# A change to a kernel

A Trainium2 kernel in raw Bass. Each change is traced through the code before it is run; then its result is given, and at the end why.

## The inputs

The reference program's inputs, by name, type and shape:

~~~text
x: float32 [128, 64, 128]
ctx_1024: float32 [128, 64, 128]
mask_1x1xSxS2_ik0: int32 [1, 1, 64, 64]
L0_attn_W_in: float32 [128, 512]
L0_attn_conv_w: float32 [4, 1, 256]
L0_attn_conv_b: float32 [256]
L0_attn_W_x: float32 [256, 96]
L0_attn_W_dt: float32 [64, 256]
L0_attn_b_dt: float32 [256]
L0_attn_A_log: float32 [256, 16]
L0_attn_D: float32 [256]
L0_attn_W_out: float32 [256, 128]
L0_xattn_Wq: float32 [128, 128]
L0_xattn_bq: float32 [128]
L0_xattn_Wk: float32 [128, 128]
L0_xattn_bk: float32 [128]
L0_xattn_Wv: float32 [128, 128]
L0_xattn_bv: float32 [128]
L0_xattn_Wo: float32 [128, 128]
L0_xattn_bo: float32 [128]
L0_ffn_weight: float32 [128, 128]
L0_ffn_aux_weight1: float32 [128, 128]
L0_ffn_aux_weight2: float32 [128, 128]
L0_ffn_bias: float32 [128]
~~~

## The kernel

This version passes the check below. Parts that the changes do not touch are left out, as marked.

~~~python
import numpy as np
import concourse.bass as bass
from concourse import mybir
from contextlib import ExitStack
def decoder_layer(nc, t, out_dram):
    F32, BF16, I32 = mybir.dt.float32, mybir.dt.bfloat16, mybir.dt.int32
    ALU, ACT, AX = mybir.AluOpType, mybir.ActivationFunctionType, mybir.AxisListType
    B, S, D = t["x"].shape
    P = 128
    NB = 8
    R = NB * S
    G = B // NB
    NP = R // P
    CH = t["L0_attn_W_out"].shape[0]
    NH2 = CH // P
    NS = t["L0_attn_A_log"].shape[1]
    KC = t["L0_attn_conv_w"].shape[0]
    DTR = t["L0_attn_W_dt"].shape[0]
    SSP = DTR + 2 * NS
    H = 16
    HD = D // H
    HP = H // 2
    NU = 2 * NP
    SP_ = KC - 1 + S
    VW = HD + 1
# ... lines 26 to 28 left out
    N4, C32 = 4, 32
    NQ = NS // N4
    NG = CH // C32
    STEPS = NQ * NG // 2
    HALF = STEPS // NH2
# ... lines 34 to 75 stand in the diff
        return (k * (STEPS // 2) + n // 2) % NST * 2 + n % 2
# ... lines 77 to 87 stand in the diff
        bank = bank_of(name, k)
        return before(k, bank) + [j[0] for j in jobs(k, bank)].index(name) + 1
    def read_before(name, bank, k):
        order = [j[0] for j in jobs(k)]
        return before(k, bank) + sum(j[1] == bank for j in jobs(k)[:order.index(name)])
    def added(eng, k, pair):
        if pair == 7:
            eng.wait_ge(work_ready, ready("y1", k + 1))
        elif pair == 3:
            eng.wait_ge(work_ready, ready("y0", k))
        else:
            eng.wait_ge(y_added, k * 6 + (pair if pair > 3 else pair + 1))
    def wait(eng, semaphore, value):
        if value > 0:
            eng.wait_ge(semaphore, value)
    ctx = ExitStack()
    with ctx:
        def sb(name, shape, dt=F32):
            return ctx.enter_context(nc.sbuf_tensor(name, shape, dt))
        def sem(name):
# ... lines 108 to 114 stand in the diff
        brows = sb("brows", [SSP, R], BF16)
        mhalf = sb("mhalf", [P, 2, NP])
        maski = sb("maski", [P, S], I32)
        maskneg = sb("maskneg", [P, S], BF16)
        w_in = sb("w_in", [P, 2 * CH])
        w_conv = sb("w_conv", [P, KC, CH])
        w_x = sb("w_x", [P, NH2, SSP])
# ... lines 122 to 136 left out
        kT = sb("kT", [P, NB, S])
        k_bd = sb("k_bd", [P, NB, HP, S])
        v_bd = sb("v_bd", [P, NB, HP, 2 * VW])
        th = sb("th", [P, NH2, R])
        h = sb("h", [P, 2, NH2, R])
        sg = sb("sg", [P, NH2, R])
        ssp = sb("ssp", [SSP + 1, 2, R])
        dt = sb("dt", [P, NH2, R])
        u = sb("u", [P, NH2, R])
# ... lines 146 to 152 stand in the diff
        yg = sb("yg", [P, NH2, R])
        x_res = sb("x_res", [P, NP, D])
        stats = sb("stats", [P, 3, NP, 6])
        mv = sb("mv", [P, 3, NP, 2])
        rstd = sb("rstd", [P, 4, 3, NP])
        eps = sb("eps", [P, 2, NP])
        zero = sb("zero", [P, 2, NP])
# ... lines 160 to 162 left out
        qT = sb("qT", [P, R])
        nmax = sb("nmax", [P, 2, H])
        pr = sb("pr", [P, 2, 2, R])
# ... lines 166 to 174 left out
        ps = ctx.enter_context(nc.psum_tensor("ps", [P, 8, 512], F32))
        da = ps[:, DA_BANK:DA_BANK + 2, :]
        bc_rows = nc.dram_tensor("bc_rows", [2, 2 * NS, R], F32, kind="Internal").ap()
        dt_rows = nc.dram_tensor("dt_rows", [2, NH2, P, R], F32, kind="Internal").ap()
        u_rows = nc.dram_tensor("u_rows", [2, NH2, P, R], F32, kind="Internal").ap()
        taps_in, bias_in, ssp_in, consts_in = sem("taps_in"), sem("bias_in"), sem("ssp_in"), sem("consts_in")
        x_loaded, ctx_loaded, xres_loaded = sem("x_loaded"), sem("ctx_loaded"), sem("xres_loaded")
        kbd_loaded = sem("kbd_loaded")
# ... lines 183 to 189 stand in the diff
        stored = sem("stored")
# ... lines 191 to 204 stand in the diff
        max_ready = sem("max_ready")
        scanned = sem("scanned")
        cs_ready = sem("cs_ready")
        ln_stats = [sem(f"ln{i}_stats") for i in range(3)]
        u_ready = sem("u_ready")
        dbu_ready = sem("dbu_ready")
        cs_pool = sem("cs_pool")
        ln_pow = [sem(f"ln{i}_pow") for i in range(3)]
        rstd_ready = [sem(f"ln{i}_rstd") for i in range(3)]
        r3_ready = sem("r3_ready")
# ... lines 215 to 222 left out
        def _(sp):
# ... lines 224 to 244 left out
            with nc.allow_non_contiguous_dma(reason="channels of small vectors go to the partitions"):
                for dst, src in for_taps:
                    sp.dma_start(dst, src).then_inc(taps_in, 16)
                sp.dma_start(x_in[:, :, :], x_rows[0]).then_inc(x_loaded, 16)
                sp.dma_start(brow[:, 0:CH], row(t["L0_attn_conv_b"], SSP)).then_inc(bias_in, 16)
                for dst, src in for_ssp:
                    sp.dma_start(dst, src).then_inc(ssp_in, 16)
                for dst, src in loads:
                    sp.dma_start(dst, src).then_inc(consts_in, 16)
            sp.dma_start(ctx_in[:, :, :], ctx_rows[0]).then_inc(ctx_loaded, 16)
            def spread_states(dst, first, group, loaded):
                for i in range(N4):
                    sp.dma_start(dst[i * C32:(i + 1) * C32, :],
                                 bc_rows[group % 2, first + i:first + i + 1, :].to_broadcast([C32, R])
                                 ).then_inc(loaded, 16)
            def spread_channels(dst, rows, group, half, loaded, blocks=slice(0, N4)):
                src = rows[group % 2, half].rearrange("(j c) r -> c j r", c=C32)[:, blocks, :]
# ... lines 262 to 273 stand in the diff
                                 kT[hh * HD:(hh + 1) * HD, :, :]).then_inc(kbd_loaded, 16)
            for k in range(-2, G + 3):
                kk = kinds(k)
                nxt = (k + 1) % 2
                if "S" in kk:
# ... lines 279 to 292 stand in the diff
                        load_keys(first)
                if "S" in kk:
                    wait(sp, exp_ready, k * STEPS * 2)
                    sp.wait_ge(dt_stored[1], (k + 1) * 16)
# ... lines 297 to 302 stand in the diff
                if "A" in kk:
                    sp.wait_ge(bank_read[bank_of("ssp", k)], read("ssp", k))
                    sp.dma_start(bc_rows[nxt], ssp[DTR:SSP, nxt, :]).then_inc(bc_stored, 16)
                if "V" in kk and k < G:
                    sp.wait_ge(o_ready, k - 2)
                    sp.dma_start(out_rows[k - 3], o[:, :, :]).then_inc(stored, 16)
                if k == -1:
                    sp.wait_ge(bank_read[bank_of("dt0", k)], read("dt0", k))
# ... lines 311 to 316 left out
                    spread_channels(dt_rep, dt_rows, 0, 0, dt_begun, slice(0, 2))
                    sp.wait_ge(u_stored[0], 16)
                    spread_channels(u_rep, u_rows, 0, 0, u_begun, slice(0, 2))
                    spread_channels(dt_rep, dt_rows, 0, 0, dt_loaded[0], slice(2, N4))
# ... lines 321 to 326 stand in the diff
                    sp.dma_start(u_rows[nxt, 1], u[:, 1, :]).then_inc(u_stored[1], 16)
                elif "A" in kk:
                    for c in range(NH2):
                        sp.wait_ge(bank_read[bank_of(f"dt{c}", k)], read(f"dt{c}", k))
# ... lines 331 to 333 left out
                    wait(sp, exp_ready, (k * STEPS + HALF) * 2)
                    sp.wait_ge(dt_stored[0], (k + 2) * 16)
                    spread_channels(dt_rep, dt_rows, k + 1, 0, dt_loaded[0])
                    wait(sp, dbu_ready, k * STEPS + HALF + 2)
                    sp.wait_ge(bc_stored, (k + 2) * 16)
                    spread_states(b_rep[:, 0, :], 0, k + 1, b_loaded[0])
                    sp.wait_ge(u_stored[0], (k + 2) * 16)
                    spread_channels(u_rep, u_rows, k + 1, 0, u_loaded[0])
                    sp.wait_ge(u_ready, (k + 1) * NH2 + 2)
                    sp.dma_start(u_rows[nxt, 1], u[:, 1, :]).then_inc(u_stored[1], 16)
# ... lines 344 to 349 stand in the diff
                if "V" in kk and k >= G:
                    sp.wait_ge(o_ready, k - 2)
                    sp.dma_start(out_rows[k - 3], o[:, :, :]).then_inc(stored, 16)
            sp.wait_ge(stored, (G + 1) * 16)
        @block.tensor
        def _(pe):
            mm = nc.tensor.matmul
            pe.wait_ge(pool_const, POOL_IDENT)
            def attention_weights():
                pe.wait_ge(consts_in, N_CONSTS * 16)
                pe.wait_ge(bank_read[bank_of("dt0", -1)], read("dt0", -1))
                pe.wait_ge(bank_read[bank_of("dt1", -1)], read("dt1", -1))
                for i in range(6):
                    last = nc.tensor.transpose(ps[:, 4 + i // 4, (i % 4) * P:(i % 4 + 1) * P], wraw[:, i, :], ident[:, :])
                last.then_inc(pe_const, 1)
# ... lines 365 to 367 left out
                mm(ps[:, 6, 0:D], fT[:, 1, :], wraw[:, 6, :], start=True, stop=True).then_inc(pe_const, 1)
                pe.wait_ge(act_const, 7)
                mm(ps[:, 7, 0:D], fT[:, 0, :], f_aux, start=True, stop=True).then_inc(pe_const, 1)
                pe.wait_ge(act_const, ACT_CONSTS)
                pe.wait_ge(dve_const, DVE_CONSTS)
            def iteration(k, par):
                kk = kinds(k)
                nxt = 1 - par
                def job(name):
                    wait(pe, bank_read[bank_of(name, k)], read(name, k) - 1)
                    return ps[:, bank_of(name, k), :]
                def wait_read(name):
                    pe.wait_ge(bank_read[bank_of(name, k)], read(name, k))
                def transposes(bank, src):
                    for i in range(NP):
                        last = nc.tensor.transpose(bank[:, i * P:(i + 1) * P], src[:, i, :], ident[:, :])
                    last.then_inc(work_ready, 1)
                def rows_times(bank, lhsT, weights, bias, residual=None):
                    mm(bank, ones_b[:, 0:P], brows[:, bias:bias + D].unsqueeze(1).to_broadcast([SSP, NP, D]),
                       start=True, stop=False, skip_group_check=True)
                    if residual is not None:
                        rows_of(bank, residual)
                    for i in range(NP):
                        last = mm(bank[:, i * D:(i + 1) * D], lhsT[:, i * P:(i + 1) * P], weights,
                                  start=False, stop=True, skip_group_check=True)
                    last.then_inc(work_ready, 1)
# ... lines 394 to 406 stand in the diff
                        mm(banks[c], identb[:, :], maskneg[:, :].unsqueeze(1).to_broadcast([P, H // 2, S]),
                           start=True, stop=False, skip_group_check=True)
                    for b in range(2):
                        for c in range(2):
# ... lines 411 to 420 stand in the diff
                    last.then_inc(work_ready, 1)
                def weigh_values(i):
                    bank = job(f"pv{i}")
                    wait_read(f"pt{2 * i}")
                    wait_read(f"pt{2 * i + 1}")
                    for c in range(HP):
                        src = prT[:, (2 * i + c // 4) % 3, :]
                        for b in range(2):
                            last = mm(bank[b * S:(b + 1) * S, c * 2 * VW:(c + 1) * 2 * VW],
                                      src[:, (c % 4) * P + b * S:(c % 4) * P + (b + 1) * S],
                                      v_bd[:, 2 * i + b, c, :], start=True, stop=True, skip_group_check=True)
                    last.then_inc(work_ready, 1)
                def base_y(half):
                    wait(pe, bank_read[Y_BANK], read("y0", k) if half == 1 else before(k, Y_BANK) + (1 if "T" in kk else 0))
                    mm(ps[:, Y_BANK, :], skip[:, half, :], h[:, par, half, :], start=True, stop=False,
                       skip_group_check=True)
                def add_y(pair, group):
                    for n in (2 * pair, 2 * pair + 1):
                        half, q, first = step_of(n)
                        for c in range(2):
                            j = first % 4 + c
                            last = mm(ps[j * C32:(j + 1) * C32, Y_BANK, :], ysel[:, :],
# ... lines 443 to 445 left out
                def piece(name):
                    first = name[-1] == "-"
                    name = name.strip("-")
                    kind, c = (name[:-1], int(name[-1])) if name[-1].isdigit() else (name, 0)
# ... lines 450 to 470 left out
                    if kind == "ssp":
# ... lines 472 to 477 left out
                        for c in range(NH2):
                            last = mm(bank[0:SSP, :], w_x[:, c, :], h[:, nxt, c, :], start=c == 0, stop=c == NH2 - 1)
# ... lines 480 to 491 left out
                    if kind == "v":
                        bank = job(name)
                        for b in range(NB):
                            for e in range(2):
                                last = mm(bank[e * S:(e + 1) * S, b * HP * HD:(b + 1) * HP * HD],
# ... lines 497 to 499 left out
                        last.then_inc(work_ready, 1)
                    if kind == "outp":
# ... lines 502 to 504 left out
                        wait_read("y1")
                        for i in range(NP):
                            for c in range(NH2):
                                last = mm(bank[:, i * D:(i + 1) * D], yg[:, c, i * P:(i + 1) * P], w_out[:, c, :],
                                          start=False, stop=c == NH2 - 1, skip_group_check=True)
                        last.then_inc(work_ready, 1)
                    if kind == "x1tr":
                        bank = job(name)
                        wait_read("outp")
                        transposes(bank, x1[:, nxt, :, :])
                    if kind == "qT":
# ... lines 516 to 523 stand in the diff
                        weigh_values(c)
                    if kind == "atr":
                        bank = job(name)
                        wait_read("pv3")
                        transposes(bank, att)
                    if kind == "wo":
                        bank = job(name)
                        wait_read("atr")
                        rows_times(bank, attT, wT[:, 3, :], CH, x1[:, par, :, :])
                    if kind == "x2tr":
                        bank = job(name)
                        wait_read("wo")
                        transposes(bank, x2)
                    if kind == "ffn":
                        bank = job(name)
# ... lines 539 to 551 stand in the diff
                        else:
# ... lines 553 to 567 stand in the diff
                        if kind in kk:
                            piece(name)
                    if k == -1 and n == 8:
                        attention_weights()
# ... lines 572 to 575 left out
        def _(act):
            A = nc.scalar.activation
            nc.scalar.preload_act_table_set("exp_and_others")
            act.wait_ge(pool_const, POOL_XTP)
            def attention_weights():
                act.wait_ge(consts_in, N_CONSTS * 16)
                for i in range(N4):
                    rows = slice(i * C32, (i + 1) * C32)
                    A(a_rep[rows, :, :], a_all[rows, :, :].rearrange("p g (q i) -> p g q i", i=N4)[:, :, :, i],
                      ACT.Exp).then_inc(act_const, 1)
                act.wait_ge(pe_const, 1)
                A(wT[:, :, :], ps[:, 4, :].rearrange("p (i d) -> p i d", i=4), ACT.Copy).then_inc(act_const, 1)
                A(fT, ps[:, 5, 0:2 * D].rearrange("p (i d) -> p i d", i=2), ACT.Copy).then_inc(act_const, 1)
                act.wait_ge(pe_const, 2)
                A(f_aux, ps[:, 6, 0:D], ACT.Copy).then_inc(act_const, 1)
# ... lines 591 to 598 left out
            def iteration(k, par):
                kk = kinds(k)
                nxt = 1 - par
                def work(name):
                    act.wait_ge(work_ready, ready(name, k))
# ... lines 604 to 606 left out
                def copy(name, dst, func=ACT.Copy, **kw):
                    src = work(name)
                    if len(dst.shape) == 3:
                        src = src.rearrange("p (i d) -> p i d", i=dst.shape[1])
                    A(dst, src, func, **kw).then_inc(bank_read[bank_of(name, k)], 1)
                def exp_da(n):
                    half, q, first = step_of(n)
                    if k == 0 and n == 0:
                        act.wait_ge(dt_begun, N4 * 16)
                    elif n % HALF == 0 or k == 0 and n == 1:
                        act.wait_ge(dt_loaded[half], (k + 1) * N4 * 16)
                    for c in range(2):
# ... lines 619 to 624 stand in the diff
                    elif group < G - 3:
                        act.wait_ge(rstd_ready[1], group + 2)
                    else:
                        act.wait_ge(rstd_ready[2], group - (G - 3) + 1)
                    for i in range(NP):
                        last = A(dst[:, i, :], src[:, i, :], ACT.Identity, bias=rstd[:, 3, w, i:i + 1],
# ... lines 631 to 639 stand in the diff
                            pair = (j - 3) // 2
                            act.wait_ge(work_ready, ready(f"pv{pair}", k - 1 if i == 3 else k))
                        copy(f"pt{j}", prT[:, j % 3, :])
                def tanh_conv0(it):
                    act.wait_ge(work_ready, ready("conv0", it))
                    A(th[:, 0, :], ps[:, bank_of("conv0", it), :], ACT.Tanh).then_inc(th_ready[0], 1)
# ... lines 646 to 650 left out
                def step_sizes():
                    wait(act, u_ready, (k + 1) * NH2)
                    for c in range(NH2):
                        wait(act, dt_stored[c], (k + 1) * 16)
                        A(dt[:, c, :], work(f"dt{c}"), ACT.Softplus).then_inc(bank_read[bank_of(f"dt{c}", k)], 1)
                def pieces_a(m):
                    if m == 3:
                        A(th[:, 1, :], work("conv1"), ACT.Tanh).then_inc(th_ready[1], 1)
                    if m == 5:
                        act.wait_ge(work_ready, ready("ssp", k))
                        A(ssp[0:SSP, nxt, :], ps[0:SSP, bank_of("ssp", k), :],
                          ACT.Copy).then_inc(bank_read[bank_of("ssp", k)], 1)
# ... lines 663 to 673 left out
                def copy_values():
                    v_new = work("v")
                    for e in range(2):
                        half = slice(e * S, (e + 1) * S)
                        last = A(v_bd[half, :, :, e * VW:e * VW + HD],
# ... lines 679 to 748 left out
                if k == 0:
                    act.wait_ge(dve_const, DVE_CONSTS)
                for m in range(STEPS):
                    if k == -1 and m == 11:
# ... lines 753 to 758 stand in the diff
                        pieces_s(m)
                    if "U" in kk:
                        pieces_u(m)
                    if "V" in kk and m == 10:
# ... lines 763 to 773 left out
        def _(dve):
            V = nc.vector
            count = {"steps": 0, "consts": 0}
            def const(ins):
                count["consts"] += 1
                ins.then_inc(dve_const, 1)
# ... lines 780 to 799 left out
            const(V.memset(w_dt[DTR:SSP, :], 0.0))
            dve.wait_ge(taps_in, N_TAPS * 16)
            for tap in range(KC):
                const(V.scalar_tensor_tensor(w_conv[:, tap, :], w_conv[:, tap, :], 0.5, w_in[:, 0:CH], ALU.mult, ALU.mult))
            assert count["consts"] == DVE_TAPS
            dve.wait_ge(bias_in, 16)
# ... lines 806 to 812 stand in the diff
            settle()
# ... lines 814 to 821 stand in the diff
            def attention_weights():
                dve.wait_ge(consts_in, N_CONSTS * 16)
                V.tensor_copy(bv_cols, bv[:, 0:1].to_broadcast([P, P])).then_inc(bv_ready, 1)
                const(V.tensor_scalar(maskneg[:, :], maski[:, :], 0, NEG, ALU.is_equal, ALU.mult))
                for c in range(NH2):
                    const(V.tensor_scalar(skip[:, c, :], ident[:, :], d_skip[:, c:c + 1], None, ALU.mult))
                dve.wait_ge(act_const, N4)
# ... lines 829 to 835 left out
            def iteration(k, par):
# ... lines 837 to 842 left out
                def work(name):
                    dve.wait_ge(work_ready, ready(name, k))
# ... lines 845 to 847 left out
                def statistics(w, src):
                    for i in range(NP):
                        last = V.bn_stats(stats[:, w, i, :], src[:, i, :])
                    step(last)
                    V.memset(unused[:, :], 0.0)
                    for i in range(NP):
                        last = V.bn_aggr(mv[:, w, i, :], stats[:, w, i, :])
                    last.then_inc(ln_stats[w], 1)
# ... lines 856 to 877 stand in the diff
                    bank = bank_of(f"pv{i}", weighed)
                    heads = ps[:, bank, 0:H * VW].rearrange("p (h d) -> p h d", d=VW)
                    step(V.reciprocal(rden[:, i % 2, :], heads[:, :, HD]))
                    V.tensor_tensor(att[:, i, :].rearrange("p (h d) -> p h d", d=HD), heads[:, :, 0:HD],
                                    rden[:, i % 2, :].unsqueeze(2).to_broadcast([P, H, HD]),
                                    ALU.mult).then_inc(bank_read[bank], 1)
                def scan(n):
                    if n % 2 == 0 and k * STEPS + n >= 2 * NST:
                        pair = n // 2 - NST
                        added(dve, k if pair >= 0 else k - 1, pair % (STEPS // 2))
                    for c in range(2):
                        dve.wait_ge(exp_ready, (k * STEPS + n) * 2 + c + 1)
                        if c == 0:
                            dve.wait_ge(dbu_ready, k * STEPS + n + 1)
                        V.tensor_tensor_scan(st[:, states(k, n), c * R:(c + 1) * R], da[:, c, :],
# ... lines 893 to 899 stand in the diff
                                    ALU.mult).then_inc(cs_ready, 1)
                def gate_y(half):
                    gated = k if half == 0 else k - 1
                    dve.wait_ge(bank_read[bank_of(f"gate{half}", gated)], read(f"gate{half}", gated))
                    V.tensor_tensor(yg[:, half, :], work(f"y{half}"), sg[:, half, :],
                                    ALU.mult).then_inc(bank_read[Y_BANK], 1)
                def first_norm():
                    statistics(0, rows(work("outp")))
                def second_norm():
                    statistics(1, rows(work("wo")))
                def third_norm(group):
                    dve.wait_ge(r3_ready, group + 1)
                    statistics(2, f)
                def end_t():
                    third_norm(k - 3)
# ... lines 915 to 930 stand in the diff
                    divide(2, step, k)
                    divide(3, step, k)
                    second_norm()
                    third_norm(k - 2)
                def silu_conv0(it):
                    dve.wait_ge(th_ready[0], it + 3)
                    dve.wait_ge(work_ready, ready("conv0", it))
                    V.scalar_tensor_tensor(h[:, it % 2, 0, :], th[:, 0, :], 1.0, ps[:, bank_of("conv0", it), :], ALU.add,
                                           ALU.mult).then_inc(bank_read[bank_of("conv0", it)], 1)
# ... lines 940 to 966 left out
                    if n == 8:
                        gate_y(0)
                def second_t(n):
                    if n == 0:
# ... lines 971 to 981 stand in the diff
                    end_t()
                    return
                if k > G:
                    if "U" in kk:
# ... lines 986 to 1016 left out
        def _(pool):
# ... lines 1018 to 1029 left out
            def iteration(k, par):
# ... lines 1031 to 1052 left out
                def third_norm(group):
                    pool.wait_ge(ln_stats[2], group + 1)
                    inverse_deviation(2, group - (G - 3))
                def dbu_of(n, group):
                    half, q, first = step_of(n)
                    if group == 0 and n == 0:
                        pool.wait_ge(u_begun, N4 * 16)
                    elif n % HALF == 0 or group == 0 and n == 1:
                        pool.wait_ge(u_loaded[half], (group + 1) * N4 * 16)
                    if half == 0 and n % 2 == 0:
                        pool.wait_ge(b_loaded[q], (group + 1) * N4 * 16)
                    wait(pool, scanned, (group * STEPS + n + 1 - NDB) * 2)
                    Q.tensor_tensor(dbu[:, (group * STEPS + n) % NDB, :].rearrange("p (c r) -> p c r", c=2), u_rep[:, first:first + 2, :],
                                    b_rep[:, q, :].unsqueeze(1).to_broadcast([P, 2, R]), ALU.mult).then_inc(dbu_ready, 1)
# ... lines 1067 to 1078 stand in the diff
                    Q.tensor_tensor(u[:, c, :], dt[:, c, :], h[:, group % 2, c, :], ALU.mult).then_inc(u_ready, 1)
                def add_ffn():
                    pool.wait_ge(bank_read[bank_of("ffn", k)], read("ffn", k))
                    wait(pool, o_ready, k - 2)
                    Q.tensor_tensor(f[:, :, :], x2[:, :, :], f[:, :, :], ALU.add).then_inc(r3_ready, 1)
                if k >= G:
# ... lines 1085 to 1093 left out
                for n in range(STEPS):
# ... lines 1095 to 1106 left out
                    if "U" in kk and n == 13:
                        add_ffn()
                    if "A" in kk and n == 15:
                        dbu_of(0, k + 1)
            over_groups(pool, iteration)
# ... lines 1112 to 1118 stand in the diff
        "L0_ffn_weight", "L0_ffn_aux_weight1", "L0_ffn_aux_weight2", "L0_ffn_bias"]
def kernel(**inputs):
    import numpy as _np
    import concourse.bacc as _bacc
    from concourse import mybir as _mybir
# ... lines 1124 to 1134 left out
~~~

## The check

Each version is built for the chip and then run in the instruction-level simulator with its race detector on. The run must end, and the outputs must be finite and agree with the reference within bounds. A version can fail by a data race, a semaphore race, a deadlock, NaN or inf, wrong values, a read of memory that it has not written, or a refusal by the build. The simulator fills memory that was never written with NaN and refuses most reads of bytes that still belong to an earlier tile.

## Change 1, to the kernel above

~~~diff
--- before.py
+++ after.py
@@ -34,42 +34,42 @@
     def step_of(n):
         half, q, pair = n // HALF, n % HALF // 2, n % 2
         return half, q, half * (NG // NH2) + 2 * pair
-    POOL_PAIRS = (0, 2, 4, 6)
-    C_PLACES = sorted({pair % NQ for pair in POOL_PAIRS})
+    POOL_C = (0, 1, 4, 5, 8, 9, 12, 13)
     def by_pool(n):
-        return n // 2 in POOL_PAIRS
+        return n in POOL_C
     def products(n, pool):
         return sum(by_pool(i) == pool for i in range(n))
     POOL_STEPS = products(STEPS, True)
     DVE_STEPS = STEPS - POOL_STEPS
+    C_PAIRS = [p for p in range(STEPS // 2) if not (by_pool(2 * p) and by_pool(2 * p + 1))]
     assert R == 512 and NH2 == 2 and NP == 4 and SSP == 96 and NS == 16 and STEPS == 16 and G % 2 == 0
     DA_BANK, C_BANK, Y_BANK = 0, 2, 3
     NST = 3
     NDB = 3
     PIECES = [
-        [("y1", 3, "T"), ("conv1-", 4, "A")],
+        [("y1", 3, "T"), ("conv1-", 4, "A"), ("sc6", 5, "U")],
         [("outp", 7, "T"), ("pt6", 5, "U"), ("pt7", 6, "U")],
         [("conv1", 4, "A")],
         [("pv3", 6, "U"), ("gate0", 5, "S"), ("x1tr", 7, "T")],
         [("ssp", 4, "A"), ("atr", 7, "U"), ("gate1", 6, "S")],
         [("wo", 7, "U"), ("qT", 5, "T"), ("dt0", 4, "A")],
-        [("sc0", 5, "T"), ("dt1", 7, "A")],
-        [("v", 4, "T")],
+        [("sc0-", 5, "T"), ("dt1", 7, "A")],
+        [("v", 4, "T"), ("sc0", 5, "T")],
         [("y0", 3, "S"), ("pt0", 5, "T"), ("pt1", 6, "T"), ("x2tr", 7, "U")],
-        [("ctr", 4, "S"), ("sc2", 5, "T")],
-        [("pv0", 4, "T"), ("ffn", 7, "U")],
+        [("ctr", 4, "S"), ("sc2-", 5, "T")],
+        [("pv0", 4, "T"), ("ffn", 7, "U"), ("sc2", 5, "T")],
         [("pt2", 5, "T"), ("pt3", 6, "T")],
-        [("xtr", 7, "B"), ("kT", 4, "S"), ("sc4", 5, "T")],
-        [("pv1", 4, "T"), ("conv0-", 7, "B")],
+        [("xtr", 7, "B"), ("kT", 4, "S"), ("sc4-", 5, "T")],
+        [("pv1", 4, "T"), ("sc4", 5, "T"), ("conv0-", 7, "B")],
         [("pt4", 5, "T"), ("pt5", 6, "T"), ("conv0", 7, "B")],
-        [("sc6", 5, "T"), ("pv2", 4, "T")]]
+        [("sc6-", 5, "T"), ("pv2", 4, "T")]]
     TAIL = [
-        [("y1", 3, "T"), ("outp", 7, "T"), ("pt6", 0, "U"), ("pt7", 1, "U"), ("pv3", 4, "U"), ("v", 2, "T"),
-         ("x1tr", 3, "T"), ("atr", 0, "U"), ("qT", 7, "T"), ("wo", 4, "U"), ("sc0", 5, "T"), ("sc2", 0, "T"),
-         ("sc4", 2, "T"), ("pt0", 7, "T"), ("pt1", 4, "T"), ("sc6", 5, "T"), ("x2tr", 4, "U"), ("pv0", 7, "T"),
-         ("pt2", 0, "T"), ("pt3", 1, "T"), ("ffn", 4, "U"), ("pv1", 7, "T"), ("pt4", 2, "T"), ("pt5", 3, "T"),
+        [("y1", 3, "T"), ("sc6", 5, "U"), ("outp", 7, "T"), ("pt6", 0, "U"), ("pt7", 1, "U"), ("pv3", 4, "U"), ("v", 2, "T"),
+         ("x1tr", 3, "T"), ("atr", 0, "U"), ("qT", 7, "T"), ("wo", 4, "U"), ("sc0-", 5, "T"), ("sc2-", 0, "T"), ("sc0", 5, "T"),
+         ("sc4-", 2, "T"), ("sc2", 0, "T"), ("pt0", 7, "T"), ("pt1", 4, "T"), ("sc6-", 5, "T"), ("sc4", 2, "T"), ("x2tr", 4, "U"),
+         ("pv0", 7, "T"), ("pt2", 0, "T"), ("pt3", 1, "T"), ("ffn", 4, "U"), ("pv1", 7, "T"), ("pt4", 2, "T"), ("pt5", 3, "T"),
          ("pv2", 7, "T")],
-        [("pt6", 0, "U"), ("pt7", 1, "U"), ("pv3", 4, "U"), ("atr", 2, "U"), ("wo", 7, "U"), ("x2tr", 3, "U"),
+        [("sc6", 5, "U"), ("pt6", 0, "U"), ("pt7", 1, "U"), ("pv3", 4, "U"), ("atr", 2, "U"), ("wo", 7, "U"), ("x2tr", 3, "U"),
          ("ffn", 5, "U")]]
     JOBS = [piece for slot in PIECES for piece in slot if piece[0][-1] != "-"]
     def states(k, n):
@@ -77,11 +77,13 @@
     def kinds(k):
         return "".join(c for c, first in (("B", -2), ("A", -1), ("S", 0), ("T", 1), ("U", 2), ("V", 3)) if first <= k < first + G)
     def jobs(k, bank=None):
-        return [j for j in (JOBS if k < G else TAIL[k - G] if k < G + 2 else []) if j[2] in kinds(k) and bank in (None, j[1])]
+        return [j for j in (JOBS if k < G else TAIL[k - G] if k < G + 2 else []) if j[0][-1] != "-" and j[2] in kinds(k) and bank in (None, j[1])]
     def before(k, bank=None):
         return sum(len(jobs(i, bank)) for i in range(-2, k))
     def bank_of(name, k):
         return next(j[1] for j in jobs(k) if j[0] == name)
+    def scored_in(i, it):
+        return it + 1 if i == 3 else it
     def ready(name, k):
         return before(k) + [j[0] for j in jobs(k)].index(name) + 1
     def read(name, k):
@@ -108,7 +110,6 @@
             return ctx.enter_context(nc.semaphore(name))
         ident = sb("ident", [P, P])
         identb = sb("identb", [P, P], BF16)
-        selc = sb("selc", [SSP, NQ, P])
         ysel = sb("ysel", [P, C32])
         ones_b = sb("ones_b", [SSP, R], BF16)
         bpart = sb("bpart", [SSP, R], BF16)
@@ -146,7 +147,7 @@
         dt_rep = sb("dt_rep", [P, NG, R])
         u_rep = sb("u_rep", [P, NG, R])
         b_rep = sb("b_rep", [P, NQ, R])
-        c_rep = sb("c_rep", [P, len(C_PLACES), R])
+        c_rep = sb("c_rep", [P, NQ, R])
         dbu = sb("dbu", [P, NDB, 2 * R])
         st = sb("st", [P, 2 * NST, 2 * R])
         brow, brest = st[0:SSP, 2 * NST - 1, 0:R], st[0:SSP, 2 * NST - 1, R:2 * R]
@@ -183,7 +184,7 @@
         bc_stored, dt_stored, u_stored = (sem("bc_stored"), [sem(f"dt_half{i}_stored") for i in range(NH2)],
                                            [sem(f"u_half{i}_stored") for i in range(NH2)])
         b_loaded = [sem(f"b{q}_loaded") for q in range(NQ)]
-        c_loaded = [sem(f"c{i}_loaded") for i in C_PLACES]
+        c_loaded = [sem(f"c{i}_loaded") for i in range(NQ)]
         dt_loaded = [sem(f"dt_half{i}_loaded") for i in range(NH2)]
         u_loaded = [sem(f"u_half{i}_loaded") for i in range(NH2)]
         dt_begun, u_begun = sem("dt_begun"), sem("u_begun")
@@ -191,14 +192,14 @@
         pool_const, act_const, dve_const, pe_const = (sem("pool_const"), sem("act_const"), sem("dve_const"),
                                                       sem("pe_const"))
         work_ready = sem("work_ready")
-        c_ready = sem("c_ready")
+        scored = sem("scored")
         y_added = sem("y_added")
         bank_read = {bank: sem(f"bank{bank}_read") for bank in range(8)}
         th_ready = [sem(f"th{c}_ready") for c in range(NH2)]
         tg_ready = sem("tg_ready")
         exp_ready = sem("exp_ready")
+        c_ready = sem("c_ready")
         f_ready = sem("f_ready")
-        pr_ready = sem("pr_ready")
         o_ready = sem("o_ready")
         dve_step = sem("dve_step")
         bv_ready = sem("bv_ready")
@@ -262,12 +263,11 @@
                 for i in range(N4):
                     sp.dma_start(dst[i * C32:(i + 1) * C32, half * N4 + blocks.start:half * N4 + blocks.stop, :],
                                  src).then_inc(loaded, 16)
-            def load_c(place, group):
-                q = C_PLACES[place]
-                last = max(pair for pair in POOL_PAIRS if pair % NQ == q)
+            def load_c(q, group):
                 if group > 0:
-                    sp.wait_ge(cs_pool, (group - 1) * POOL_STEPS + products(2 * last + 2, True))
-                spread_states(c_rep[:, place, :], NS + N4 * q, group, c_loaded[place])
+                    wait(sp, cs_pool, (group - 1) * POOL_STEPS + products(2 * (q + NQ) + 2, True))
+                    wait(sp, c_ready, (group - 1) * len(C_PAIRS) + sum(p <= q + NQ for p in C_PAIRS))
+                spread_states(c_rep[:, q, :], NS + N4 * q, group, c_loaded[q])
             def load_keys(first):
                 for hh in range(first, first + 4):
                     sp.dma_start(k_bd[hh * HD:(hh + 1) * HD, :, hh % HP, :],
@@ -279,14 +279,14 @@
                     wait(sp, dbu_ready, k * STEPS)
                     for q in (2, 3):
                         spread_states(b_rep[:, q, :], N4 * q, k, b_loaded[q])
-                    load_c(1, k)
+                    load_c(2, k)
                 if "A" in kk and k + 2 < G:
                     sp.wait_ge(bank_read[bank_of("xtr", k - 1)], read("xtr", k - 1))
                     sp.dma_start(x_in[:, :, :], x_rows[k + 2]).then_inc(x_loaded, 16)
                 if "T" in kk:
                     sp.wait_ge(bank_read[bank_of("kT", k - 1)], read("kT", k - 1))
                     if "U" in kk:
-                        sp.wait_ge(work_ready, ready("sc6", k - 1))
+                        sp.wait_ge(scored, (k - 1) * NP)
                     else:
                         sp.wait_ge(pool_const, POOL_CONSTS)
                     for first in range(0, H, 4):
@@ -297,6 +297,7 @@
                     spread_channels(dt_rep, dt_rows, k, 1, dt_loaded[1])
                     sp.wait_ge(u_stored[1], (k + 1) * 16)
                     spread_channels(u_rep, u_rows, k, 1, u_loaded[1])
+                    load_c(3, k)
                     if "T" in kk:
                         sp.wait_ge(bank_read[bank_of("outp", k)], read("outp", k))
                     sp.dma_start(x_res[:, :, :], x_rows[k]).then_inc(xres_loaded, 16)
@@ -321,6 +322,7 @@
                     spread_channels(u_rep, u_rows, 0, 0, u_loaded[0], slice(2, N4))
                     spread_states(b_rep[:, 1, :], N4, 0, b_loaded[1])
                     load_c(0, 0)
+                    load_c(1, 0)
                     sp.wait_ge(bank_read[bank_of("dt1", k)], read("dt1", k))
                     sp.dma_start(dt_rows[nxt, 1], dt[:, 1, :]).then_inc(dt_stored[1], 16)
                     sp.wait_ge(u_ready, 2)
@@ -344,6 +346,7 @@
                     wait(sp, dbu_ready, k * STEPS + HALF + 4)
                     spread_states(b_rep[:, 1, :], N4, k + 1, b_loaded[1])
                     load_c(0, k + 1)
+                    load_c(1, k + 1)
                 if "S" in kk and k + 1 < G:
                     sp.wait_ge(bank_read[bank_of("ctr", k)], read("ctr", k))
                     sp.dma_start(ctx_in[:, :, :], ctx_rows[k + 1]).then_inc(ctx_loaded, 16)
@@ -394,13 +397,13 @@
                 def rows_of(bank, src, first=False):
                     mm(bank, ident[:, :], src.rearrange("p i d -> p (i d)"), start=first, stop=False,
                        skip_group_check=True)
-                def scores(j):
-                    i = j // 2
-                    job(f"sc{j}")
-                    wait(pe, bank_read[bank_of(f"sc{j}", k) + 1], read_before(f"sc{j}", bank_of(f"sc{j}", k) + 1, k))
-                    first = bank_of(f"sc{j}", k)
+                def scores(i):
+                    name, it = f"sc{2 * i}", scored_in(i, k)
+                    first = bank_of(name, it)
+                    wait(pe, bank_read[first], read(name, it) - 1)
+                    wait(pe, bank_read[first + 1], before(it, first + 1) if it > k else read_before(name, first + 1, k))
                     banks = [ps[:, first, :], ps[:, first + 1, :]]
-                    if j == 0:
+                    if i == 0:
                         wait_read("qT")
                         pe.wait_ge(kbd_loaded, k * H * 16)
                     for c in range(2):
@@ -411,10 +414,18 @@
                             half = slice(c * HP * HD, (c + 1) * HP * HD)
                             last = mm(banks[c][b * S:(b + 1) * S, :], qT[half, (2 * i + b) * S:(2 * i + b + 1) * S],
                                       k_bd[half, 2 * i + b, :, :], start=False, stop=True, skip_group_check=True)
+                    last.then_inc(scored, 1)
+                def less_maxima(i):
+                    first = bank_of(f"sc{2 * i}", k)
+                    pe.wait_ge(max_ready, (k - (2 if i == 3 else 1)) * NP + i + 1)
+                    for c in range(2):
+                        last = mm(ps[:, first + c, :], ident[:, :],
+                                  nmax[:, i % 2, c * HP:(c + 1) * HP].unsqueeze(2).to_broadcast([P, HP, S]),
+                                  start=False, stop=True, skip_group_check=True)
                     last.then_inc(work_ready, 1)
                 def transpose_probs(j):
                     bank = job(f"pt{j}")
-                    pe.wait_ge(pr_ready, (k - (2 if j >= 6 else 1)) * NP + j // 2 + 1)
+                    wait_read(f"sc{j // 2 * 2}")
                     for c in range(HP // 2):
                         last = nc.tensor.transpose(bank[:, c * P:(c + 1) * P], pr[:, j // 2 % 2, j % 2, c * P:(c + 1) * P],
                                                    ident[:, :])
@@ -516,8 +527,10 @@
                         bank = job(name)
                         wait_read("x1tr")
                         mm(bank, wT[:, 0, :], x1T[:, :], start=True, stop=True).then_inc(work_ready, 1)
-                    if kind == "sc":
-                        scores(c)
+                    if kind == "sc" and first:
+                        scores(c // 2)
+                    if kind == "sc" and not first:
+                        less_maxima(c // 2)
                     if kind == "pt":
                         transpose_probs(c)
                     if kind == "pv":
@@ -539,13 +552,15 @@
                         wait_read("x2tr")
                         rows_times(bank, attT, w_ffn[:, :], CH + D)
                 def products_of(pair, group):
-                    end = 2 * pair + 2
-                    if by_pool(2 * pair):
-                        pe.wait_ge(cs_pool, group * POOL_STEPS + products(end, True))
-                    else:
-                        pe.wait_ge(cs_ready, group * DVE_STEPS + products(end, False))
+                    for by in {by_pool(2 * pair), by_pool(2 * pair + 1)}:
+                        if by:
+                            pe.wait_ge(cs_pool, group * POOL_STEPS + products(2 * pair + 2, True))
+                        else:
+                            pe.wait_ge(cs_ready, group * DVE_STEPS + products(2 * pair + 2, False))
                 if k >= G:
-                    for name, _, _ in jobs(k):
+                    for name, _, kind in TAIL[k - G] if k < G + 2 else []:
+                        if kind not in kk:
+                            continue
                         if name == "y1":
                             products_of(HALF - 1, k - 1)
                             add_y(HALF - 1, k - 1)
@@ -553,15 +568,11 @@
                             piece(name)
                     return
                 for n in range(STEPS):
-                    if "S" in kk and n % 2 == 0 and not by_pool(n):
-                        wait(pe, cs_ready, k * DVE_STEPS + products(n, False))
-                        mm(ps[:, C_BANK, :], selc[:, step_of(n)[1], :], ssp[0:SSP, par, :], start=True,
-                           stop=True).then_inc(c_ready, 1)
                     if "T" in kk and n == 0:
                         products_of(HALF - 1, k - 1)
                         add_y(HALF - 1, k - 1)
                     for pair in range(HALF - 1):
-                        if "S" in kk and n == 2 * pair + (3 if by_pool(2 * pair) else 2):
+                        if "S" in kk and n == 2 * pair + (3 if by_pool(2 * pair + 1) else 2):
                             products_of(pair, k)
                             add_y(pair, k)
                     for name, _, kind in PIECES[n]:
@@ -619,6 +630,10 @@
                         wait(act, scanned, (k * STEPS + n - 1) * 2 + c + 1)
                         A(batches(da[:, c, :])[:, :, 1:], batches(dt_rep[:, first + c, :])[:, :, 1:], ACT.Exp,
                           scale=a_rep[:, first + c, q:q + 1]).then_inc(exp_ready, 1)
+                def copy_c(pair):
+                    act.wait_ge(c_loaded[pair % NQ], (k + 1) * N4 * 16)
+                    wait(act, cs_ready, k * DVE_STEPS + products(2 * pair, False))
+                    A(ps[:, C_BANK, :], c_rep[:, pair % NQ, :], ACT.Copy).then_inc(c_ready, 1)
                 def normalise(w, group, src, dst, done):
                     if w < 2:
                         act.wait_ge(rstd_ready[w], group + 1)
@@ -631,9 +646,9 @@
                                  scale=rstd[:, 1, w, i:i + 1])
                     last.then_inc(done, 1)
                 def exp_probs(i):
-                    scored = k - 1 if i == 3 else k
-                    act.wait_ge(bank_read[bank_of(f"sc{2 * i}", scored)], read(f"sc{2 * i}", scored))
-                    A(pr[:, i % 2, :, :], pr[:, i % 2, :, :], ACT.Exp).then_inc(pr_ready, 1)
+                    act.wait_ge(work_ready, ready(f"sc{2 * i}", k))
+                    bank = bank_of(f"sc{2 * i}", k)
+                    A(pr[:, i % 2, :, :], ps[:, bank:bank + 2, :], ACT.Exp).then_inc(bank_read[bank], 1)
                 def copy_probs(i):
                     for j in (2 * i, 2 * i + 1):
                         if j >= 3:
@@ -753,6 +768,8 @@
                         attention_weights()
                     if "S" in kk:
                         exp_da(m)
+                    if "S" in kk and m % 2 == 0 and m // 2 in C_PAIRS:
+                        copy_c(m // 2)
                     if k == 0 and m == 0:
                         tanh_conv0(-1)
                     if "S" in kk and m != 5:
@@ -806,7 +823,6 @@
             const(V.tensor_scalar(brow[:, 0:CH], brow[:, 0:CH], 0.5, None, ALU.mult))
             bias_rows(slice(0, CH))
             assert count["consts"] == DVE_CONV
-            const(V.memset(selc[:, :, :], 0.0))
             const(V.memset(da, 0.0))
             V.memset(o[:, :, :], 0.0).then_inc(stored, 16)
             dve.wait_ge(pool_const, POOL_CONSTS)
@@ -814,8 +830,6 @@
             const(V.tensor_copy(identb[:, :], ident[:, :]))
             for e in range(2):
                 const(V.memset(v_bd[e * S:(e + 1) * S, :, :, e * VW + HD:e * VW + HD + 1], 1.0))
-            const(V.tensor_copy(selc[DTR:SSP, :, :].rearrange("p q (i c) -> p (q i) c", c=C32),
-                                ident[DTR:SSP, DTR + NS:SSP].unsqueeze(2).to_broadcast([2 * NS, NS, C32])))
             for i in range(N4):
                 rows = slice(i * C32, (i + 1) * C32)
                 const(V.tensor_copy(ysel[rows, :], ident[rows, rows]))
@@ -856,22 +870,15 @@
                 def silu(name, dst, tanh):
                     V.scalar_tensor_tensor(dst, tanh, 1.0, work(name), ALU.add,
                                            ALU.mult).then_inc(bank_read[bank_of(name, k)], 1)
-                def scores(i, it):
-                    scored = it - 1 if i == 3 else it
-                    dve.wait_ge(work_ready, ready(f"sc{2 * i}", scored))
-                    bank = bank_of(f"sc{2 * i}", scored)
-                    return bank, ps[:, bank:bank + 2, :].rearrange("p c (h s) -> p (c h) s", s=S)
                 def pair_max(i, it):
-                    _, src = scores(i, it)
+                    first = bank_of(f"sc{2 * i}", scored_in(i, it - 1 if i == 3 else it))
+                    dve.wait_ge(scored, (it - (2 if i == 3 else 1)) * NP + i + 1)
+                    if i >= 2:
+                        dve.wait_ge(work_ready, ready(f"sc{2 * i - 4}", it - 1 if i == 3 else it))
+                    elif it > 1:
+                        dve.wait_ge(work_ready, ready(f"sc{2 * i + 4}", it - 1 if i == 0 else it))
+                    src = ps[:, first:first + 2, :].rearrange("p c (h s) -> p (c h) s", s=S)
                     V.tensor_reduce(nmax[:, i % 2, :], src, AX.X, ALU.max, negate=True).then_inc(max_ready, 1)
-                def subtract_max(i, it):
-                    bank, src = scores(i, it)
-                    dve.wait_ge(max_ready, (it - (2 if i == 3 else 1)) * NP + i + 1)
-                    if i >= 2:
-                        dve.wait_ge(work_ready, ready(f"pt{2 * i - 3}", it - 1 if i == 3 else it))
-                    V.tensor_tensor(pr[:, i % 2, :, :].rearrange("p c (h s) -> p (c h) s", s=S), src,
-                                    nmax[:, i % 2, :].unsqueeze(2).to_broadcast([P, H, S]),
-                                    ALU.add).then_inc(bank_read[bank], 1)
                 def divide(i, step, it):
                     weighed = it - 1 if i == 2 else it
                     dve.wait_ge(work_ready, ready(f"pv{i}", weighed))
@@ -893,7 +900,7 @@
                                              dbu[:, (k * STEPS + n) % NDB, c * R:(c + 1) * R], 0.0, ALU.mult, ALU.add).then_inc(scanned, 1)
                 def times_c(n):
                     dve.wait_ge(scanned, (k * STEPS + n + 1) * 2)
-                    dve.wait_ge(c_ready, k * (DVE_STEPS // 2) + products(n, False) // 2 + 1)
+                    dve.wait_ge(c_ready, k * len(C_PAIRS) + C_PAIRS.index(n // 2) + 1)
                     both = st[:, states(k, n), :].rearrange("p (c r) -> p c r", c=2)
                     V.tensor_tensor(both, both,
                                     ps[:, C_BANK, :].unsqueeze(1).to_broadcast([P, 2, R]),
@@ -915,16 +922,13 @@
                     pair_max(3, k)
                     gate_y(1)
                     divide(2, step, k)
-                    subtract_max(3, k)
                     first_norm()
                     divide(3, step, k)
                     second_norm()
                     for i in range(3):
                         pair_max(i, k)
-                        subtract_max(i, k)
                     divide(0, step, k)
                     pair_max(3, k + 1)
-                    subtract_max(3, k + 1)
                     divide(1, step, k)
                     third_norm(k - 2)
                 def end_u():
@@ -971,11 +975,7 @@
                         gate_y(1)
                     if n == 1:
                         first_norm()
-                    if n in (7, 10, 13):
-                        subtract_max((n - 7) // 3, k)
                 def second_u(n):
-                    if n == 0:
-                        subtract_max(3, k)
                     if n == 5:
                         second_norm()
                 if k == G:
@@ -1067,12 +1067,10 @@
                 def times_c(n):
                     pool.wait_ge(scanned, (k * STEPS + n + 1) * 2)
                     pair = n // 2
-                    place = C_PLACES.index(pair % NQ)
-                    if n % 2 == 0:
-                        pool.wait_ge(c_loaded[place], (k + 1) * N4 * 16)
+                    pool.wait_ge(c_loaded[pair % NQ], (k + 1) * N4 * 16)
                     both = st[:, states(k, n), :].rearrange("p (c r) -> p c r", c=2)
                     Q.tensor_tensor(both, both,
-                                    c_rep[:, place, :].unsqueeze(1).to_broadcast([P, 2, R]), ALU.mult).then_inc(cs_pool, 1)
+                                    c_rep[:, pair % NQ, :].unsqueeze(1).to_broadcast([P, 2, R]), ALU.mult).then_inc(cs_pool, 1)
                 def step_input(c, group):
                     pool.wait_ge(bank_read[bank_of(f"dt{c}", group - 1)], read(f"dt{c}", group - 1))
                     wait(pool, u_stored[c], group * 16)
@@ -1112,7 +1110,7 @@
 N_TAPS, N_SSP, N_CONSTS = 2, 3, 20
 POOL_IDENT, POOL_XTP, POOL_CONSTS = 2, 3, 8
 ACT_CONSTS = 10
-DVE_SSP, DVE_TAPS, DVE_CONV, DVE_CONSTS = 4, 8, 17, 40
+DVE_SSP, DVE_TAPS, DVE_CONV, DVE_CONSTS = 4, 8, 17, 38
 _INS = ["x", "ctx_1024", "mask_1x1xSxS2_ik0", "L0_attn_W_in", "L0_attn_conv_w", "L0_attn_conv_b", "L0_attn_W_x",
         "L0_attn_W_dt", "L0_attn_b_dt", "L0_attn_A_log", "L0_attn_D", "L0_attn_W_out", "L0_xattn_Wq",
         "L0_xattn_bq", "L0_xattn_Wk", "L0_xattn_bk", "L0_xattn_Wv", "L0_xattn_bv", "L0_xattn_Wo", "L0_xattn_bo",
~~~

### Trace

1. The hunks, in order.
 - Step tables: `POOL_C`, `C_PAIRS`, `PIECES` and `TAIL` gain "sc-" entries, and `sc6` becomes a "U" job. `jobs` drops "-" names; `scored_in` is new.
 - SBUF: `selc` removed; `c_rep` goes from 2 to 4 places.
 - Semaphores: `c_loaded` goes from 2 to 4, `scored` in, `pr_ready` out.
 - SP: `load_c(q, group)` is called for all four q; `load_keys` waits on `scored`.
 - PE: `scores` incs `scored`; `less_maxima` adds nmax by matmul; `transpose_probs` waits for the sc read. `products_of`, the tail loop and the removed C matmul change too.
 - ACT: `copy_c` fills bank 2; `exp_probs` reads PSUM.
 - DVE: selc constants gone, `subtract_max` gone, `pair_max` and `times_c` waits changed.
 - Pool: `times_c` indexes by q. `DVE_CONSTS` goes 40 to 38.

2. Step split. S=64, HD=8, HP=8, HALF=8. `POOL_C` holds pairs 0, 2, 4, 6, as before. `C_PAIRS` = [1, 3, 5, 7], using q = 1, 3, 1, 3. POOL_STEPS = DVE_STEPS = 8. `products_of` iterates over a one-element set for every pair, and `by_pool(2 * pair + 1)` equals `by_pool(2 * pair)`, so the y schedule stands.

3. Does `load_c` overwrite a place still being read? For q=0 and group g it waits `cs_pool` at 8(g-1)+products(10)=+6, past pair 4. For q=2 it is +8, past pair 6. For q=1, `c_ready` is 4(g-1)+3, past pair 5; for q=3 it is +4, past pair 7. Every last reader is covered. `c_loaded[q]` gets 4x16 per group, waits ask for the full (k+1)*64, and the next group's DMAs start only after the consumer passed its wait. The Trainium skill says only the full count shows landed data; these waits use it.

4. Is `bc_rows` rewritten under a load? `load_c(3, k)` reads `bc_rows[k % 2]`, rewritten in iteration k+1. Before that write SP runs `load_c(2, k+1)` and `load_c(3, k+1)`, waiting `cs_pool` 8k+8 and `c_ready` 4k+4. Those increments follow every C load of group k. Group 0 has q=0, 1 at k=-1 and q=2, 3 at k=0, each read only in k≥0. Closed.

5. Can SP block itself? `load_c(1, k+1)` needs `c_ready` 4k+3, from ACT at m=10 of iteration k. `load_c(3, k)` precedes the outp wait; the printed waits before it concern iteration k-1 or stores already issued. ACT needs it at m=6. No printed cycle.

6. `copy_c`: at m=2 of iteration k it waits `cs_ready` 8k; at m=6, 8k+2; at m=10, 8k+4; at m=14, 8k+6. Those are all earlier DVE reads of bank 2. DVE waits `c_ready` 4k+1..4k+4, matching `C_PAIRS.index`. ACT therefore never touches bank 2 with DVE. PE's first tail use of bank 2 is `v`, after `products_of(7, G-1)`, hence after all DVE products. An fp32 ScalarE write into PSUM is legal by the Trainium skill's PSUM page. The second DVE operand `both` is SBUF, so only one input is PSUM.

7. Job order. PE runs slot 6 `sc0-`, `dt1`; slot 7 `v`, `sc0`. The increments of `work_ready` follow JOBS order because `scores` incs only `scored`. Tail 0 likewise: `sc0-`, `sc2-`, `sc0`, `sc4-`, `sc2`, `pt0`, `pt1`, `sc6-`, `sc4`. The tail loop now walks TAIL with the kind filter, so "-" pieces run.

8. Banks for `scores(i)`. For i=0, bank 5 waits through qT and bank 6 through gate1. For i=3, `it = k+1`; `sc6` heads bank 5 of that iteration, so the wait is before(k+1, 5), including pt4, and before(k+1, 6), including pt5. In tail 0, sc2 waits atr (bank 0) and pt7 (bank 1); sc4 waits v and x1tr; sc6- waits the sc0 read, and that ACT read covers banks 5 and 6. At it=G+1, TAIL[1] has sc6 in bank 5, so `bank_of` finds it.

9. Does `less_maxima` accumulate? The mask matmul with `start=True` covers all 512 columns, which sets the bits. Between `sc0-` and `sc0` PE writes banks 7, 4 and 3; between `sc2-` and `sc2`, 4, 7 and possibly 3; between `sc6-` and the next `sc6`, 4 and 3. No `first_mm` lands in 5 or 6. In tail 0 `sc2-` to `sc2` touches 5, 6, 2, 3; `sc4-` to `sc4` touches 0, 1, 7, 4, 5, 6. The bits survive. Identity times nmax broadcast to [128, 8, 64] gives 512 columns of -max for eight heads, c selecting the half; the layout agrees with `(c h)`.

10. Maxima counts. `pair_max(3, it)` waits `scored` 4(it-1), bank from sc6 in `it`. `less_maxima(3)` in k waits `max_ready` (k-2)*4+4, the maxima of groups through k-2. For i=0, k=1 it waits 1. PE writes after that wait, so DVE and PE do not meet in the bank; ACT waits `work_ready` before reading.

11. nmax reuse: i=2 waits sc0 in `it`; i=3 waits sc2 in it-1; i=0 waits sc4 in it-1; i=1 waits sc6 in `it`, which exists once it>1. Each is the last PE reader of that half.

12. pr reuse without the old pt wait: ACT writes pr[0] for i=2 after `sc4`, slot 13, and pt0/pt1 ran in slot 8. For i=3 it is `sc6` after pt2/pt3. In tail 0 `sc4` stands after `pt1`. The Trainium skill's TensorE page says matmuls complete in program order, so `work_ready` at sc4 covers these reads. `transpose_probs` waits the sc read, which ACT posts once pr is written; bank 6 is protected by the same wait.

13. k_bd: SP waits `scored` 4(k-1), all score matmuls of earlier iterations. It does not wait for `less_maxima`, which does not read k_bd. Correct.

14. Deadlock through order: `exp_probs(3)` now depends on PE slot 0, thus y1 and conv1- (pv2 read). The old `subtract_max(3, k)` in `second_u(0)` already followed `gate_y(1)`, which needs y1. The printed tail puts `divide(2)` before it as well; the main-loop site of `divide` is left out. `exp_probs(1)` now follows pv0 and ffn, `exp_probs(2)` follows pv1 and so the kT read; the ACT call sites are left out. In tail 0, DVE runs max 0, 1, 2, divide(0), max 3; PE reaches sc6- without max 2 or max 3, then sc4 needs max 2, already done. No cycle there.

15. Constants: two `const(` lines go, 40-2=38. No printed reader of `selc` or `pr_ready` remains. SBUF grows 4096-2048=2048 bytes per partition, total not formable. Semaphores grow by two.

16. Forecast: no printed line gives a race, wrong value or bad count. The riskiest new access is the late PE add into the score banks with DVE and ACT reading them, closed by `pe.wait_ge(max_ready, ...)` and `act.wait_ge(work_ready, ready(...))`. The residual risk is an ACT order in unprinted lines against the later sc positions. A pass is expected.

Verdict before the run: it passes the check (chance of passing: 80 in 100).

### Result

The version passed the check.

## Why change 1 passed

A near version failed with a data race:

~~~text
PsumBankConflict: PSUM bank conflict (core 0): Activation READ(ps) and the earlier DVE READ(ps) both use PSUM bank 5, partitions 0-31, and nothing orders them: the earlier instruction is DVE instruction #155 and engine Activation is only synchronized with DVE instructions through #152.
Prior Instruction I-9857 : DVE TensorReduce wait:S[work_ready]>=37 out=[dt.float32@nmax_set+16:[[32, 128], [1, 16]]] in=[dt.float32@ps_set+2560:[[4096, 128], [64, 16], [1, 64]]] op=AluOpType.max axis=AxisListType.X negate=True  update:S[max_ready]++1
[cut]
~~~

From that version to this one:

~~~diff
--- before.py
+++ after.py
@@ -48,5 +48,5 @@
     NDB = 3
     PIECES = [
-        [("sc6", 5, "U"), ("y1", 3, "T"), ("conv1-", 4, "A")],
+        [("y1", 3, "T"), ("conv1-", 4, "A"), ("sc6", 5, "U")],
         [("outp", 7, "T"), ("pt6", 5, "U"), ("pt7", 6, "U")],
         [("conv1", 4, "A")],
~~~

The easiest place to break is the slot order behind `work_ready`. `ready` counts a job's place in JOBS, but y1 comes from `add_y(HALF - 1, k - 1)`, which PE runs before `for name, _, kind in PIECES[n]`. Its increment line is left out; `added` waiting on `ready("y1", k + 1)` implies it. So y1 must stand before sc6 in slot 0.

Recount: iterations -2 to 1 hold 2, 6, 11 and 28 jobs, so `before(2)` is 47. Here y1 is 48 and sc6 is 49, and `exp_probs(3)` waits for 49. PE gives that only after `less_maxima(3)` has waited for `max_ready` 4, the DVE reduce of those scores.

In the near version sc6 was listed first, so ACT waited for 48, which y1's increment meets. The message's reduce waits for `work_ready` 37, which is `ready("sc2", 1)`: `pair_max(3, 2)` on bank 5. The ACT read is likely `exp_probs(3)` in iteration 2. y1 orders it only behind the DVE products that `products_of` awaits. That two engines may not use one bank and quadrant together comes from the message and from the Trainium skill's PSUM page, reads against reads included. The slot order is the code's own rule.

On a chip. No chip run of this version is shown, and a pass in the simulator leaves that open.

The trace in hindsight. The forecast was right, with the deciding point only half closed. Step 7 came nearest: its "increments of `work_ready` follow JOBS order because `scores` incs only `scored`" is a true conclusion with half its reason, since y1 is issued outside the piece loop and slot 0 was not walked. Step 10 leaned on that order with "ACT waits `work_ready` before reading"; for sc6 in iteration 2 this holds because the count is 49, not 48. Step 14 noted that sc6 follows y1 but used it only for deadlock. Steps 14 and 16 left the ACT call sites open, as they are not printed; the result settles that doubt for the simulator.

To carry over. Where waits on one shared semaphore are computed from a job table, compare the table's order with the order in which the engine really increments, including jobs issued outside the table's loop, whenever an entry is added to or moved within a slot.
